# A change to a kernel

A Trainium2 kernel in raw Bass. Each change is traced through the code before it is run; then its result is given, and at the end why.

## The inputs

The reference program's inputs, by name, type and shape:

~~~text
x: float32 [32, 64, 128]
ctx_1024: float32 [32, 1601, 128]
mask_BxS2_ik0: int32 [32, 1601]
mask_1x1xSxS2_bk1: bool [1, 1, 64, 1601]
mask_BxSxS2_bk1: bool [32, 64, 1601]
L0_xattn_Wq: float32 [128, 128]
L0_xattn_bq: float32 [128]
L0_xattn_Wk: float32 [128, 128]
L0_xattn_bk: float32 [128]
L0_xattn_Wv: float32 [128, 128]
L0_xattn_bv: float32 [128]
L0_attn_W_to: float32 [64, 128]
L0_attn_log_decay: float32 [32]
L0_attn_frequencies: float32 [32]
L0_attn_W_from: float32 [128, 64]
L0_attn_ln1_g: float32 [128]
L0_attn_ln1_b: float32 [128]
L0_attn_ln3_g: float32 [128]
L0_attn_ln3_b: float32 [128]
L0_attn_W_ffn1: float32 [512, 128]
L0_attn_b_ffn1: float32 [512]
L0_attn_W_ffn2: float32 [128, 512]
L0_attn_b_ffn2: float32 [128]
L0_ffn_Wg: float32 [128, 16]
L0_ffn_w1: float32 [16, 128, 512]
L0_ffn_w2: float32 [16, 512, 128]
L1_xattn_Wq: float32 [128, 128]
L1_attn_W_attn: float32 [128, 256]
L1_attn_b_attn: float32 [256]
L1_attn_W_k2: float32 [128, 128]
L1_attn_b_k2: float32 [128]
L1_attn_W_proj: float32 [128, 128]
L1_attn_b_proj: float32 [128]
L1_ffn_uzman_embeddings: float32 [8, 128]
L1_ffn_W1: float32 [8, 128, 512]
L1_ffn_b1: float32 [8, 512]
L1_ffn_W2: float32 [8, 512, 128]
L1_ffn_b2: float32 [8, 128]
L1_ffn_onbellek_durumu: float32 [8]
L2_xattn_W_q: float32 [128, 128]
L2_xattn_W_k: float32 [128, 128]
L2_xattn_W_v: float32 [128, 128]
L2_xattn_W_o: float32 [128, 128]
L2_attn_W_in: float32 [512, 128]
L2_attn_conv_w: float32 [256, 1, 4]
L2_attn_conv_b: float32 [256]
L2_attn_W_x: float32 [96, 256]
L2_attn_W_dt: float32 [256, 64]
L2_attn_b_dt: float32 [256]
L2_attn_log_A: float32 [256, 16]
L2_attn_D_param: float32 [256]
L2_attn_W_out: float32 [128, 256]
L2_attn_ln_w: float32 [128]
L2_attn_ln_b: float32 [128]
L2_ffn_W_base: float32 [128, 128]
L2_ffn_b_base: float32 [128]
L2_ffn_Wd1: float32 [8, 128, 32]
L2_ffn_bd1: float32 [8, 32]
L2_ffn_Wd2: float32 [8, 32, 128]
L2_ffn_bd2: float32 [8, 128]
L2_ffn_Wa_down: float32 [8, 128, 64]
L2_ffn_ba_down: float32 [8, 64]
L2_ffn_Wa_up: float32 [8, 64, 128]
L2_ffn_ba_up: float32 [8, 128]
L3_xattn_Wq: float32 [128, 128]
L3_xattn_bq: float32 [128]
L3_xattn_Wk: float32 [128, 128]
L3_xattn_bk: float32 [128]
L3_xattn_Wv: float32 [128, 128]
L3_xattn_bv: float32 [128]
L3_attn_w_qkv: float32 [384, 128]
L3_attn_w_out: float32 [128, 128]
L3_ffn_w_gate: float32 [352, 128]
L3_ffn_w_up: float32 [352, 128]
L3_ffn_w_down: float32 [128, 352]
~~~

## The kernel

This version passes the check below. Parts that the changes do not touch are left out, as marked.

~~~python
from contextlib import ExitStack
import numpy as np
import concourse.bass as bass
from concourse import mybir
F32 = mybir.dt.float32
BF16 = mybir.dt.bfloat16
I32 = mybir.dt.int32
U32 = mybir.dt.uint32
U8 = mybir.dt.uint8
ALU = mybir.AluOpType
ACT = mybir.ActivationFunctionType
AX = mybir.AxisListType
P = 128
B, S, D = 32, 64, 128
TOK = B * S
# ... lines 16 to 23 left out
class Steps:
    def __init__(self, sem, *parts):
        self.sem, self.where, self.order, self.next = sem, {}, [], 0
        base = 0
        for times, names, *copies in parts:
            for i, n in enumerate(names):
                assert n not in self.where, n
                self.where[n] = (base + i + 1, len(names))
            self.order += names * times
            base += times * len(names)
    def at(self, name, t=0):
        first, per = self.where[name]
        return self.sem, t * per + first
    def before(self, name, t, rounds=1):
        first, per = self.where[name]
        assert first - rounds * per >= 1, name
        return self.sem, t * per + (first - rounds * per)
    def did(self, name):
        assert self.order[self.next] == name, (self.order[self.next], name)
        self.next += 1
        return self.sem
class RoundSteps(Steps):
# ... lines 46 to 58 left out
    def did(self, name):
        sem, amount = self.inc(name)
        assert amount == 1, name
        return sem
# ... lines 63 to 81 left out
        self.core, self.nc, self.name, self.ctx = core, core.nc, name, ExitStack()
# ... lines 83 to 90 left out
    def sem(self, name):
        return self.ctx.enter_context(self.nc.semaphore(f"{self.name}_{name}"))
# ... lines 93 to 100 left out
        self.V = [name(n) for n in LN_STEPS_V + ["T2"] * turned]
# ... lines 102 to 108 left out
def ln_vector(c, dve, V, A, PE, tp, n=None):
# ... lines 110 to 123 left out
        at = slice(4 * i, 4 * i + 4)
# ... lines 125 to 145 left out
def ln_scalar(c, act, V, A, PE, tp, n=None):
# ... lines 147 to 180 left out
def ln_tensor(c, pe, V, A, PE, tp, n=None):
# ... lines 182 to 195 left out
        block = s.block()
        @block.sync
        def _(sp):
            sp.dma_start(c.x[:, :, :], a["x"].rearrange("(t p) d -> p t d", p=P)).then_inc(loaded, 16)
            sp.dma_start(c.ident[:, :], a["c_ident"]).then_inc(loaded, 16)
            sp.wait_ge(loaded, 32)
        @block.vector
        def _(dve):
            nc.vector.memset(c.eps[:, :], EPS).then_inc(eps_set, 1)
            dve.wait_ge(eps_set, 1)
# ... lines 206 to 208 left out
        block = s.block()
        @block.sync
        def _(sp):
            sp.dma_start(c.a["out"].rearrange("(t p) d -> p t d", p=P), c.x[:, :, :]).then_inc(stored, 16)
            sp.wait_ge(stored, 16)
# ... lines 214 to 245 left out
        V = RoundSteps(s.sem("vector_steps"), LN_V + [f"q{i}" for i in range(4)] + ["qbk", "xbv"],
                       [f"ctxT1{g}" for g in range(NG)] + ["oT"] + [f"pT{g}" for g in V_PT] + ["x", "rinv", "o"] +
                       ["masked", "nmax"])
# ... lines 249 to 255 left out
        block = s.block()
# ... lines 257 to 296 left out
        def _(pool):
            pool.wait_ge(*A.at("qk3"))
            def body(r, u, third):
                if not kind(r)[2]:
                    return
                if kind(r)[0]:
                    pool.wait_ge(*PE.at("scores", r - 2))
                if not indicated:
                    pool.wait_ge(mask_in[u], 32 * third + 32)
                    if kind(r)[1]:
                        pool.wait_ge(*A.at("shift", r - 1))
                nc.gpsimd.tensor_copy(qk1[:, u, :], qkT[:, bass.ds(P * r, P)]).then_inc(tile_made, 1)
                if not indicated:
                    nc.gpsimd.tensor_scalar(out_[:, :], mask[:, u, :], 0.0, None, ALU.is_equal).then_inc(out_made, 1)
            rounds(pool, body)
# ... lines 312 to 479 left out
def causal_cross_attention(c, name):
    with Stage(c, name) as s:
        nc, a = c.nc, c.a
        G = NT // 4
# ... lines 484 to 496 left out
        V = Steps(s.sem("vector_steps"), (1, LN_V), (G, ["keysT", "q", "masked", "max", "less", "rows", "rinv", "probs",
                                                        "oT", "x"]))
        A = Steps(s.sem("scalar_steps"), (1, LN_A), (G, ["keys", "qk", "exp", "probsT"]))
        PE = Steps(s.sem("tensor_steps"), (1, LN_P), (G, ["keysT", "q", "qk", "scores", "probsT", "oT", "out"]))
# ... lines 501 to 503 left out
        block = s.block()
        @block.sync
        def _(sp):
            sp.dma_start(w[:, :], a[f"{name}_Wq"]).then_inc(loaded, 16)
            sp.dma_start(wT[:, :], a[f"{name}_WqT"]).then_inc(loaded, 16)
            sp.dma_start(mask[:, :], a["c_pair_causal"]).then_inc(loaded, 16)
            for b in (0, 1):
                src = a["ctx"].rearrange("(t b) k d -> b k t d", b=2)[b, 0:S, :, :]
                sp.dma_start(keys_all[S * b:S * b + S, :, :], src).then_inc(loaded, 16)
        @block.tensor
        def _(pe):
# ... lines 515 to 517 left out
            for g in range(0, G):
# ... lines 519 to 544 left out
        def _(dve):
            ln_vector(c, dve, V, A, PE, tp)
            for g in range(0, G):
# ... lines 548 to 570 left out
        def _(act):
            ln_scalar(c, act, V, A, PE, tp)
            act.wait_ge(loaded, 80)
            for g in range(0, G):
                act.wait_ge(*PE.before("oT", g))
                nc.scalar.copy(keys[:, :, :], keys_all[:, bass.ds(4 * g, 4), :]).then_inc(A.did("keys"), 1)
                act.wait_ge(*PE.at("qk", g))
                nc.scalar.copy(qk[:, :], pqk[:, :]).then_inc(A.did("qk"), 1)
                act.wait_ge(*V.at("less", g))
                nc.scalar.activation(sc[:, :, :], sc[:, :, :], ACT.Exp).then_inc(A.did("exp"), 1)
                act.wait_ge(*PE.at("probsT", g))
                nc.scalar.copy(probsT[:, :, :], four(tp[1])).then_inc(A.did("probsT"), 1)
def of(tag, *names):
    return [f"{tag}_{n}" for n in names]
def self_attention(c, name):
    G = NT // 4
# ... lines 587 to 590 left out
    def groups_in(p):
        u = p - 6 * ((p // 6))
        return [(GROUP[u], p // 6 + AHEAD)] if 0 <= p and p // 6 + AHEAD < G else []
# ... lines 594 to 598 left out
    with Stage(c, name) as s:
# ... lines 600 to 605 left out
        qT, kT = (s.sb(n, [P, G, 512]) for n in ("qT", "kT"))
# ... lines 607 to 610 left out
        V = Steps(s.sem("vector_steps"), (1, LN_V))
        A = Steps(s.sem("scalar_steps"), (1, LN_A))
        PE = Steps(s.sem("tensor_steps"), (1, LN_P))
# ... lines 614 to 616 left out
        block = s.block()
        @block.sync
        def _(sp):
            sp.dma_start(w[:, :, :], a[f"{name}_w"].rearrange("n p d -> p n d")).then_inc(loaded, 16)
            sp.dma_start(cos[:, :], a["c_cos"]).then_inc(loaded, 16)
            sp.dma_start(sin[:, :], a["c_sin"]).then_inc(loaded, 16)
            sp.dma_start(h.eight[:, :], a["c_eight_heads"]).then_inc(loaded, 16)
            sp.dma_start(swap[:, :], a["c_swap"]).then_inc(loaded, 16)
            sp.dma_start(wo[:, :], a[f"{name}_wo"]).then_inc(loaded, 16)
        @block.gpsimd
        def _(pool):
            nc.gpsimd.memset(v[:, :, :, DH], 1.0).then_inc(filled, 1)
            nc.gpsimd.memset(v_swapped[:, :, :, DH], 1.0).then_inc(filled, 1)
            pool.wait_ge(loaded, 96)
            def add(kind, g):
                pool.wait_ge(*h.large.read((kind + "0", g)))
                pool.wait_ge(*h.large.read((kind + "1", g)))
                nc.gpsimd.tensor_tensor((kT if kind == "k" else qT)[:, g, :], straight[kind][g % 2][:, :], turned[kind][g % 2][:, :],
                                        ALU.add).then_inc(added[kind], 1)
            def spread(p):
                pool.wait_ge(added["k"], p // 4 + 1)
                rows_spread(c, pool, h, p, kT[:, p // 4, P * (p % 4):P * (p % 4) + P])
            add("k", 0)
            add("q", 0)
            spread(0)
            spread(1)
            add("k", 1)
            add("q", 1)
            for p in range(2, J):
                spread(p)
                if p in (3, 9):
                    add("k", 2 + p // 6)
                if p in (5, 11):
                    add("q", 2 + p // 6)
# ... lines 651 to 770 left out
def two_step_attention(c, name):
    G = NT // 4
# ... lines 773 to 779 left out
    def groups_in(p):
        return [(GROUP[p - 8 * g + 8], g) for g in range(1, G) if 0 <= p - 8 * g + 8 < len(GROUP)]
# ... lines 782 to 788 left out
    with Stage(c, name) as s:
# ... lines 790 to 797 left out
        qT, kT, k2T = (s.sb(n, [P, G, 512]) for n in ("qT", "kT", "k2T"))
# ... lines 799 to 804 left out
        V = Steps(s.sem("vector_steps"), (1, LN_V))
        A = Steps(s.sem("scalar_steps"), (1, LN_A))
        PE = Steps(s.sem("tensor_steps"), (1, LN_P))
        tp = [h.turn[:, 0, :], h.turn[:, 1, :]]
        block = s.block()
        eights = lambda m: m.rearrange("p (h d) -> p h d", d=DH)
        @block.sync
        def _(sp):
            sp.dma_start(causal[:, :], a["c_causal"]).then_inc(loaded, 16)
            sp.dma_start(strict[:, :], a["c_strict"]).then_inc(loaded, 16)
            sp.dma_start(h.eight[:, :], a["c_eight_heads"]).then_inc(loaded, 16)
            sp.dma_start(w[:, :, :], a[f"{name}_w"].rearrange("n p d -> p n d")).then_inc(loaded, 16)
            sp.dma_start(bias[:, :], a[f"{name}_bias"]).then_inc(loaded, 16)
            sp.dma_start(wp[:, :], a[f"{name}_W_proj"]).then_inc(loaded, 16)
            sp.dma_start(bp[:, :], a[f"{name}_b_proj"].broadcast_to([P, D])).then_inc(loaded, 16)
            sp.dma_start(gate[:, :], a["c_gate"]).then_inc(loaded, 16)
            sp.dma_start(swap[:, :], a["c_swap"]).then_inc(loaded, 16)
            sp.dma_start(shift[:, :], a["c_shift"]).then_inc(loaded, 16)
# ... lines 823 to 998 left out
def spectral_layer(c, name):
    F2 = P
    with Stage(c, name) as s:
# ... lines 1002 to 1028 left out
        V = Steps(s.sem("vector_steps"),
# ... lines 1030 to 1032 left out
        A = Steps(s.sem("scalar_steps"), (1, ["omega", "decay", "sine", "half"] + n1.A + n2.A + ["u1", "u3"] + n3.A),
                  (4, [f"g{i}" for i in range(4)]))
        PE = Steps(s.sem("tensor_steps"), (1, n2.P + [f"u{i}" for i in range(4)]), (S, ["step"], 2),
# ... lines 1036 to 1039 left out
        block = s.block()
        @block.sync
        def _(sp):
            sp.dma_start(raw[:, 0:1], a[f"{name}_decay"]).then_inc(loaded, 16)
            sp.dma_start(raw[:, 1:2], a[f"{name}_freq"]).then_inc(loaded, 16)
            sp.dma_start(halves[:, :], a["c_halves"]).then_inc(loaded, 16)
            sp.dma_start(freq[:, :], a["c_freq"]).then_inc(loaded, 16)
            sp.dma_start(cols[:, :], a[f"{name}_cols"]).then_inc(loaded, 16)
            sp.dma_start(wto[:, :], a[f"{name}_W_toT"]).then_inc(loaded, 16)
            sp.dma_start(wfrom[:, :], a[f"{name}_W_fromT"]).then_inc(loaded, 16)
            sp.dma_start(w1[:, :], a[f"{name}_W1T"]).then_inc(loaded, 16)
            sp.dma_start(b1[:, :], a[f"{name}_b1"]).then_inc(loaded, 16)
            sp.dma_start(w2[:, :, :], a[f"{name}_W2T"].rearrange("(c p) d -> p c d", p=P)).then_inc(loaded, 16)
            sp.dma_start(b2[:, :], a[f"{name}_b2"].broadcast_to([P, D])).then_inc(loaded, 16)
        @block.tensor
        def _(pe):
# ... lines 1056 to 1065 left out
            for k in range(0, S // 2):
                for u in (0, 1):
                    t = 2 * k + u
                    pe.wait_ge(*V.before("clip", t))
# ... lines 1070 to 1084 left out
            for i in range(0, 4):
                for k in range(4):
                    pe.wait_ge(*(A.at(f"g{k - 2}", i) if k >= 2 else A.before(f"g{k + 2}", i)))
# ... lines 1088 to 1090 left out
                pe.wait_ge(*V.before("x", i))
# ... lines 1092 to 1149 left out
        def _(act):
            act.wait_ge(loaded, 176)
            nc.scalar.activation(omega[:, :], raw[:, 1:2], ACT.Tanh).then_inc(A.did("omega"), 1)
            nc.scalar.activation(decay[:, :], raw[:, 0:1], ACT.Sigmoid).then_inc(A.did("decay"), 1)
            act.wait_ge(*A.at("omega"))
            nc.scalar.activation(sine[:, :], omega[:, :], ACT.Sin, scale=0.1).then_inc(A.did("sine"), 1)
            nc.scalar.activation(half[:, :], omega[:, :], ACT.Sin, scale=0.05).then_inc(A.did("half"), 1)
            ln_scalar(c, act, V, A, PE, tp, n1)
            ln_scalar(c, act, V, A, PE, tp, n2)
            for i in (1, 3):
                act.wait_ge(*PE.at(f"u{i}"))
                nc.scalar.copy(uT[:, 512 * i:512 * i + 512], big[0:F2, 1, :]).then_inc(A.did(f"u{i}"), 1)
            ln_scalar(c, act, V, A, PE, tp, n3)
            for i in range(0, 4):
                act.wait_ge(*PE.before("out", i))
                for k in range(4):
                    act.wait_ge(*PE.at(f"h{k}", i))
                    nc.scalar.activation(g[:, k, :], tp[k % 2], ACT.Gelu, bias=b1[:, k:k + 1]).then_inc(A.did(f"g{k}"), 1)
def capacity_experts(c, name):
    E, CAP, F = 16, TOK // 16, 512
    FC = F // P
    with Stage(c, name) as s:
# ... lines 1172 to 1202 left out
        V = Steps(s.sem("vector_steps"),
# ... lines 1204 to 1208 left out
        A = Steps(s.sem("scalar_steps"), (1, LN_A + ["exp", "sT1", "sT3"]), (E, ["relu"], 2))
        PE = Steps(s.sem("tensor_steps"), (1, LN_P + ["logits", "counts"] + [f"sT{i}" for i in range(4)]),
# ... lines 1211 to 1215 left out
        block = s.block()
# ... lines 1217 to 1239 left out
        def _(pool):
            pool.wait_ge(*V.at("to"))
            pool.wait_ge(zeroed, 16)
            for t in range(NT):
                nc.gpsimd.indirect_dma_start(dispatched, bass.IndirectOffsetOnAxis(ap=to[:, t:t + 1], axis=0), c.xn[:, t, :], None,
                                             bounds_check=TOK - 1, oob_is_err=False).then_inc(sent, 16)
            pool.wait_ge(*V.at("frm"))
            pool.wait_ge(stored, 16)
            for t in range(NT):
                nc.gpsimd.indirect_dma_start(got[:, t, :], None, results, bass.IndirectOffsetOnAxis(ap=frm[:, t:t + 1], axis=0),
                                             bounds_check=TOK - 1, oob_is_err=False).then_inc(fetched, 16)
        @block.tensor
        def _(pe):
# ... lines 1253 to 1273 left out
            for e2 in range(0, E // 2):
                for u in (0, 1):
# ... lines 1276 to 1281 left out
                    pe.wait_ge(*V.before("out", e, 2))
# ... lines 1283 to 1359 left out
        def _(act):
            ln_scalar(c, act, V, A, PE, tp)
            act.wait_ge(*V.at("less"))
            nc.scalar.activation(ex[:, :, :], ex[:, :, :], ACT.Exp).then_inc(A.did("exp"), 1)
            for i in (1, 3):
                act.wait_ge(*PE.at(f"sT{i}"))
                nc.scalar.copy(slotsT[:, 512 * i:512 * i + 512], tp[1]).then_inc(A.did(f"sT{i}"), 1)
            for e2 in range(0, E // 2):
                for u in (0, 1):
                    e = 2 * e2 + u
                    act.wait_ge(*PE.at("h", e))
                    nc.scalar.activation(hT[:, u, :, :].rearrange("p c k -> p (c k)"), ph[:, u, :], ACT.Relu)\
                        .then_inc(A.did("relu"), 1)
def routed_experts(c, name):
    E, F = 8, 512
    FC = F // P
    with Stage(c, name) as s:
# ... lines 1377 to 1405 left out
        V = Steps(s.sem("vector_steps"), (1, ["ones", "bonus"] + LN_V + ["emb2"] + ROUTE + ["wT0", "wT2"] +
                                          [f"b2_{i}" for i in range(4)]), (E, [f"x{i}" for i in range(4)], 2))
        A = Steps(s.sem("scalar_steps"), (1, LN_A + ["sq", "tn", "te", "exp", "wT1", "wT3"]),
                  (E, ["b1e"] + [f"g{i}{k}" for i in range(4) for k in range(FC)], 2))
        PE = Steps(s.sem("tensor_steps"), (1, LN_P + ["sim", "te"] + [f"wT{i}" for i in range(4)] + [f"b2_{i}" for i in range(4)]),
# ... lines 1411 to 1414 left out
        block = s.block()
        @block.sync
        def _(sp):
            sp.dma_start(emb[:, :], a[f"{name}_embT"]).then_inc(loaded, 16)
            sp.dma_start(te[:, :], a[f"{name}_bonus"].broadcast_to([P, E])).then_inc(loaded, 16)
            sp.dma_start(iota[:, :, :], a["c_eight"]).then_inc(loaded, 16)
            sp.dma_start(b1[:, :, :], a[f"{name}_b1"]).then_inc(loaded, 16)
            sp.dma_start(b2[:, :], a[f"{name}_b2"]).then_inc(loaded, 16)
            def load(e, u):
                sp.dma_start(w1[:, u, :], a[f"{name}_W1"][bass.ds(e, 1), :, :].rearrange("a d f -> (a d) f"))\
                    .then_inc(w_in[u], 16)
                sp.dma_start(w2[:, u, :, :], a[f"{name}_W2"][bass.ds(e, 1), :, :].rearrange("a (c p) d -> p (a c) d", p=P))\
                    .then_inc(w_in[u], 16)
            load(0, 0)
            load(1, 1)
            for e2 in range(1, E // 2):
                for u in (0, 1):
                    sp.wait_ge(*PE.at("out3", 2 * e2 + u - 2))
                    load(2 * e2 + u, u)
        @block.tensor
        def _(pe):
# ... lines 1436 to 1461 left out
            for e2 in range(0, E // 2):
                for u in (0, 1):
                    e = 2 * e2 + u
                    pe.wait_ge(w_in[u], 32 * e2 + 32)
                    for i in range(4):
                        for k in range(FC):
                            if i or u:
                                pe.wait_ge(*A.at(f"g{i - 1}{k}" if i else f"g3{k}", e if i else e - 1))
                            else:
                                pe.wait_ge(*A.before(f"g3{k}", e))
# ... lines 1472 to 1474 left out
                        pe.wait_ge(*(V.at(f"x{i - 2}", e) if i >= 2 else V.before(f"x{i + 2}", e)))
# ... lines 1476 to 1481 left out
        def _(dve):
# ... lines 1483 to 1541 left out
            nc.vector.tensor_tensor(part2[:, :, :], hit2[:, :, :], wt[:, :, 1:2].broadcast_to([P, NT, E]), ALU.mult)\
                .then_inc(V.did("part2"), 1)
            dve.wait_ge(*V.at("part2"))
            nc.vector.tensor_tensor(weights[:, :, :], part1[:, :, :], part2[:, :, :], ALU.add).then_inc(V.did("weights"), 1)
            for i in (0, 2):
                dve.wait_ge(*PE.at(f"wT{i}"))
                nc.vector.tensor_copy(weightsT[:, 512 * i:512 * i + 512], tp[0][0:E, :]).then_inc(V.did(f"wT{i}"), 1)
            for i in range(4):
                dve.wait_ge(*PE.at(f"b2_{i}"))
                xs = c.x[:, 4 * i:4 * i + 4, :].rearrange("p i d -> p (i d)")
                nc.vector.tensor_tensor(xs, po[:, i % 2, :], xs, ALU.add).then_inc(V.did(f"b2_{i}"), 1)
            dve.wait_ge(*V.at("b2_3"))
            for e2 in range(0, E // 2):
                for u in (0, 1):
                    e = 2 * e2 + u
                    for i in range(4):
                        dve.wait_ge(*V.before(f"x{i}", e))
                        dve.wait_ge(*PE.at(f"out{i}", e))
                        for j in range(4):
                            xs = c.x[:, 4 * i + j, :]
                            last = nc.vector.scalar_tensor_tensor(out=xs, in0=po[:, i % 2, P * j:P * j + P],
                                                                  scalar=weights[:, 4 * i + j, bass.ds(e, 1)], in1=xs,
                                                                  op0=ALU.mult, op1=ALU.add)
                        last.then_inc(V.did(f"x{i}"), 1)
        @block.scalar
        def _(act):
            ln_scalar(c, act, V, A, PE, tp)
            act.wait_ge(*V.at("ln_xn3"))
            act.wait_ge(*A.at("ln_xn3"))
            nc.scalar.activation(c.sq[:, :, :], c.xn[:, :, :], ACT.Square).then_inc(A.did("sq"), 1)
            act.wait_ge(*V.at("tn"))
            nc.scalar.activation(tn[:, :], tn[:, :], ACT.Sqrt).then_inc(A.did("tn"), 1)
            act.wait_ge(*V.at("te"))
            nc.scalar.activation(te[:, :], te[:, :], ACT.Sqrt).then_inc(A.did("te"), 1)
            act.wait_ge(*V.at("gap"))
            nc.scalar.activation(ex[:, :], gap[:, :], ACT.Exp).then_inc(A.did("exp"), 1)
            for i in (1, 3):
                act.wait_ge(*PE.at(f"wT{i}"))
                nc.scalar.copy(weightsT[:, 512 * i:512 * i + 512], tp[1][0:E, :]).then_inc(A.did(f"wT{i}"), 1)
            for e2 in range(0, E // 2):
                for u in (0, 1):
                    e = 2 * e2 + u
                    act.wait_ge(*A.before("g33", e))
                    nc.scalar.copy(b1e[:, u, :], b1[:, bass.ds(e, 1), :].rearrange("p a k -> p (a k)")).then_inc(A.did("b1e"), 1)
                    act.wait_ge(*A.at("b1e", e))
                    for i in range(4):
                        for k in range(FC):
                            if k == 0:
                                act.wait_ge(*(PE.at(f"out{i - 2}", e) if i >= 2 else PE.before(f"out{i + 2}", e)))
                            act.wait_ge(*PE.at(f"h{i}{k}", e))
                            nc.scalar.activation(g[:, i % 2, k, :], ph[:, k, :], ACT.Gelu, bias=b1e[:, u, k:k + 1]).then_inc(A.did(f"g{i}{k}"), 1)
def selective_scan_layer(c, name):
    N, R, HALF = 16, 64, 2
    DT_MIN, DT_MAX = 0.001, 0.1
    with Stage(c, name) as s:
        nc, a = c.nc, c.a
        cols = s.sb("cols", [P, 2])
        win = s.sb("win", [P, 4 * D])
        taps, cb = s.sb("taps", [P, HALF, 4]), s.sb("cb", [P, HALF])
        wx, wdt = s.sb("wx", [P, HALF, R + 2 * N]), s.sb("wdt", [R, HALF * P])
        bdt, dp = s.sb("bdt", [P, HALF]), s.sb("dp", [P, HALF])
        la, na = s.sb("la", [P, HALF, N]), s.sb("na", [P, HALF, N])
        wo = s.sb("wo", [P, HALF, D])
        zeros = s.sb("zeros", [P, P])
        hT = s.sb("hT", [P, TOK])
        xi = s.sb("xi", [P, HALF, TOK])
        zs = s.sb("zs", [P, HALF, TOK])
        cv = s.sb("u", [P, HALF, TOK])
        dt = s.sb("dt", [P, HALF, TOK])
        xbc = s.sb("xbc", [R + 2 * N, TOK])
        bb, cc = s.sb("bb", [P, 2, TOK]), s.sb("cc", [P, 2, TOK])
        da, db = s.sb("da", [P, HALF, TOK]), s.sb("db", [P, HALF, TOK])
        hs = [[db[:, 0, :], db[:, 1, :]], [c.sq[:, :, :].rearrange("p t d -> p (t d)"), hT[:, :]]]
        ps = s.ps("all", [P, 8, 512])
        loaded, stored = s.sem("loaded"), s.sem("stored")
        b_in, c_in = [s.sem("b_in0"), s.sem("b_in1")], [s.sem("c_in0"), s.sem("c_in1")]
        n1 = Norm(c, turned=False)
        n2 = Norm(c, "in", c.xn, xi[:, 0, :].rearrange("p (t d) -> p t d", d=D), hT, cols[:, 0:1], cols[:, 1:2], of="ln")
        quads = [(hf, i) for hf in range(HALF) for i in range(4)]
        V = Steps(s.sem("vector_steps"),
# ... lines 1622 to 1632 stand in the diff
        tp = [ps[:, 6 + i, :] for i in (0, 1)]
        seq = lambda m: m.rearrange("p (b q) -> p b q", q=S)
        block = s.block()
        @block.sync
        def _(sp):
            for dst, src in ((cols[:, :], a[f"{name}_cols"]), (win[:, :], a[f"{name}_W_inT"]),
                             (taps[:, :, :], a[f"{name}_conv_w"].rearrange("(h p) k -> p h k", p=P)),
                             (wx[:, :, :], a[f"{name}_W_xT"].rearrange("(h p) n -> p h n", p=P)),
                             (wdt[:, :], a[f"{name}_W_dtT"]), (la[:, :, :], a[f"{name}_log_A"].rearrange("(h p) n -> p h n", p=P)),
                             (wo[:, :, :], a[f"{name}_W_outT"].rearrange("(h p) n -> p h n", p=P)),
                             (cb[:, :], a[f"{name}_vecs"][0]), (bdt[:, :], a[f"{name}_vecs"][1]), (dp[:, :], a[f"{name}_vecs"][2])):
                sp.dma_start(dst, src).then_inc(loaded, 16)
            sp.wait_ge(*V.at("xbc2"))
            sp.wait_ge(*A.at("xbc3"))
            sp.dma_start(a["scratch_rows"], xbc[R:R + 2 * N, :]).then_inc(stored, 16)
            sp.wait_ge(stored, 16)
            def load(n, u):
                sp.dma_start(bb[:, u, :], a["scratch_rows"][bass.ds(n, 1), :].broadcast_to([P, TOK])).then_inc(b_in[u], 16)
                sp.dma_start(cc[:, u, :], a["scratch_rows"][bass.ds(n + N, 1), :].broadcast_to([P, TOK])).then_inc(c_in[u], 16)
            load(0, 0)
# ... lines 1653 to 1659 stand in the diff
            ln_tensor(c, pe, V, A, PE, tp, n2)
            pe.wait_ge(*V.at("in_T2"))
            pe.wait_ge(*A.at("in_T3"))
            pe.wait_ge(loaded, 160)
            order = [(blk, i) for pair in (0, 1) for i in range(4) for blk in (pair, 2 + pair)]
            for n, (blk, i) in enumerate(order):
                if n >= 4:
                    pe.wait_ge(*(V.at(f"xi{(n - 4) // 2}") if blk < 2 else A.at(f"z{(n - 4) // 2}")))
                nc.tensor.matmul(ps[:, (0 if blk < 2 else 2) + i % 2, :], win[:, P * blk:P * blk + P], hT[:, 512 * i:512 * i + 512],
                                 start=True, stop=True).then_inc(PE.did(f"in{n}"), 1)
            pe.wait_ge(*A.at("u1"))
            for i in range(4):
                if i >= 2:
                    pe.wait_ge(*(A if i % 2 else V).at(f"xbc{i - 2}"))
                for hf in range(HALF):
                    last = nc.tensor.matmul(ps[0:R + 2 * N, 4 + i % 2, :], wx[:, hf, :], cv[:, hf, 512 * i:512 * i + 512],
                                            start=(hf == 0), stop=(hf == 1))
                last.then_inc(PE.did(f"xbc{i}"), 1)
            pe.wait_ge(*V.at("xbc2"))
            pe.wait_ge(*A.at("xbc3"))
            for n, (hf, i) in enumerate(quads):
                if n >= 4:
                    pe.wait_ge(*V.at(f"pre{n - 4}"))
                nc.tensor.matmul(ps[:, n % 4, :], wdt[:, P * hf:P * hf + P], xbc[0:R, 512 * i:512 * i + 512],
                                 start=True, stop=True).then_inc(PE.did(f"dt{n}"), 1)
            pe.wait_ge(*V.at("dt"))
            for b in range(8):
                nc.tensor.matmul(ps[:, b, :], zeros[:, :], cv[:, 0, 0:512], start=True, stop=False, skip_group_check=True)
            for n2_ in range(0, N // 2):
# ... lines 1689 to 1695 stand in the diff
                        last.then_inc(PE.did(f"y{hf}"), 1)
            for b in range(8):
                last = nc.tensor.matmul(ps[:, b, :], zeros[:, :], cv[:, 0, 0:512], start=False, stop=True, skip_group_check=True)
            last.then_inc(PE.did("ysum"), 1)
            pe.wait_ge(*V.at("gate1"))
            for i in range(4):
                for j in range(4):
                    t = 4 * i + j
                    for hf in range(HALF):
# ... lines 1705 to 1719 stand in the diff
            dve.wait_ge(*A.at("la"))
            nc.vector.tensor_scalar(na[:, :, :], la[:, :, :], -1.0, None, ALU.mult).then_inc(V.did("na"), 1)
            nc.vector.memset(da[:, :, :], 0.0).then_inc(V.did("da0"), 1)
            ln_vector(c, dve, V, A, PE, tp, n1)
            ln_vector(c, dve, V, A, PE, tp, n2)
            order = [(hf, i) for hf in (0, 1) for i in range(4)]
            for n, (hf, i) in enumerate(order):
                dve.wait_ge(*PE.at(f"in{2 * n}"))
                nc.vector.tensor_copy(xi[:, hf, 512 * i:512 * i + 512], ps[:, i % 2, :]).then_inc(V.did(f"xi{n}"), 1)
            dve.wait_ge(*V.at("xi7"))
            for hf in range(HALF):
                x3, u3 = seq(xi[:, hf, :]), seq(cv[:, hf, :])
                nc.vector.tensor_scalar(cv[:, hf, :], xi[:, hf, :], taps[:, hf, 3:4], cb[:, hf:hf + 1], ALU.mult, ALU.add)\
                    .then_inc(V.did(f"cv{hf}3"), 1)
                for k in (2, 1, 0):
                    m = 3 - k
                    dve.wait_ge(*V.at(f"cv{hf}{k + 1}"))
                    nc.vector.scalar_tensor_tensor(out=u3[:, :, m:S], in0=x3[:, :, 0:S - m], scalar=taps[:, hf, k:k + 1],
                                                   in1=u3[:, :, m:S], op0=ALU.mult, op1=ALU.add).then_inc(V.did(f"cv{hf}{k}"), 1)
            for i in (0, 2):
                dve.wait_ge(*PE.at(f"xbc{i}"))
                nc.vector.tensor_copy(xbc[:, 512 * i:512 * i + 512], ps[0:R + 2 * N, 4, :]).then_inc(V.did(f"xbc{i}"), 1)
            for n, (hf, i) in enumerate(quads):
                dve.wait_ge(*PE.at(f"dt{n}"))
                nc.vector.tensor_scalar(dt[:, hf, 512 * i:512 * i + 512], ps[:, n % 4, :], bdt[:, hf:hf + 1], 0.0, ALU.add, ALU.min)\
                    .then_inc(V.did(f"pre{n}"), 1)
            dve.wait_ge(*A.at("ln"))
            nc.vector.tensor_scalar(dt[:, :, :], dt[:, :, :], DT_MIN, DT_MIN, ALU.add, ALU.max).then_inc(V.did("low"), 1)
            dve.wait_ge(*V.at("low"))
            nc.vector.tensor_scalar(dt[:, :, :], dt[:, :, :], DT_MAX, None, ALU.min).then_inc(V.did("dt"), 1)
            dve.wait_ge(*V.at("dt"))
            nc.vector.tensor_tensor(xi[:, :, :], dt[:, :, :], cv[:, :, :], ALU.mult).then_inc(V.did("dtu"), 1)
            for n2_ in range(0, N // 2):
# ... lines 1753 to 1766 stand in the diff
                                               in1=ps[:, 4 * hf:4 * hf + 4, :].rearrange("p i n -> p (i n)"),
                                               op0=ALU.mult, op1=ALU.add).then_inc(V.did(f"skip{hf}"), 1)
                dve.wait_ge(*V.at(f"skip{hf}"))
                nc.vector.tensor_tensor(xi[:, hf, :], db[:, hf, :], zs[:, hf, :], ALU.mult).then_inc(V.did(f"gate{hf}"), 1)
            nc.vector.tensor_tensor(c.x[:, :, :], c.x[:, :, :], c.xn[:, :, :], ALU.add).then_inc(V.did("res"), 1)
            dve.wait_ge(*V.at("res"))
            for i in range(4):
                dve.wait_ge(*PE.at(f"out{i}"))
                xs = c.x[:, 4 * i:4 * i + 4, :].rearrange("p i d -> p (i d)")
                nc.vector.tensor_tensor(xs, ps[:, i, :], xs, ALU.add).then_inc(V.did(f"x{i}"), 1)
        @block.scalar
        def _(act):
            act.wait_ge(loaded, 160)
            nc.scalar.activation(la[:, :, :], la[:, :, :], ACT.Exp).then_inc(A.did("la"), 1)
            ln_scalar(c, act, V, A, PE, tp, n1)
            ln_scalar(c, act, V, A, PE, tp, n2)
            for n, (hf, i) in enumerate(quads):
                act.wait_ge(*PE.at(f"in{2 * n + 1}"))
                nc.scalar.activation(zs[:, hf, 512 * i:512 * i + 512], ps[:, 2 + i % 2, :], ACT.Silu).then_inc(A.did(f"z{n}"), 1)
            for hf in range(HALF):
                act.wait_ge(*V.at(f"cv{hf}0"))
                nc.scalar.activation(cv[:, hf, :], cv[:, hf, :], ACT.Silu).then_inc(A.did(f"u{hf}"), 1)
            for i in (1, 3):
                act.wait_ge(*PE.at(f"xbc{i}"))
                nc.scalar.copy(xbc[:, 512 * i:512 * i + 512], ps[0:R + 2 * N, 5, :]).then_inc(A.did(f"xbc{i}"), 1)
            act.wait_ge(*V.at("pre7"))
            nc.scalar.activation(dt[:, :, :], dt[:, :, :], ACT.Exp).then_inc(A.did("e"), 1)
            act.wait_ge(*A.at("e"))
            nc.scalar.activation(dt[:, :, :], dt[:, :, :], ACT.Ln, bias=1.0).then_inc(A.did("ln"), 1)
            act.wait_ge(*V.at("dt"))
            for n2_ in range(0, N // 2):
                for u in (0, 1):
                    n = 2 * n2_ + u
                    for hf in range(HALF):
                        act.wait_ge(*V.before(f"scan{hf}", n))
                        nc.scalar.activation(seq(da[:, hf, :])[:, :, 1:S], seq(dt[:, hf, :])[:, :, 1:S], ACT.Exp,
                                             scale=na[:, hf, bass.ds(n, 1)]).then_inc(A.did(f"da{hf}"), 1)
def chosen_adapters(c, name):
    E, HID, R = 8, 32, 64
    with Stage(c, name) as s:
        nc, a = c.nc, c.a
        wd1, bd1 = s.sb("wd1", [P, 2 * P]), s.sb("bd1", [P, 2])
        wd2, bd2 = s.sb("wd2", [P, 2, D]), s.sb("bd2", [P, E])
        wad, bad = s.sb("wad", [P, 4 * P]), s.sb("bad", [P, 4])
        wau, bau = s.sb("wau", [P, 4, D]), s.sb("bau", [E, D])
        wb, bb = s.sb("wb", [P, D]), s.sb("bb", [P, D])
        rank, diag = s.sb("rank", [P, E, B]), s.sb("diag", [E, E])
        ones = s.sb("ones", [P, P])
        hid = s.sb("hid", [P, 2, 512])
        diff, sq = s.sb("diff", [P, 2, 512]), s.sb("sq", [P, 2, 512])
        loss = s.sb("loss", [P, E, B])
        full = s.sb("full", [P, E, B])
        least, vote, most = s.sb("least", [P, B]), s.sb("vote", [P, E, B]), s.sb("most", [P, B])
        hot = s.sb("hot", [P, E, B])
        mask = s.sb("mask", [P, 4, B])
        own, hot8 = s.sb("own", [E, E, B]), s.sb("hot8", [E, B])
        xg, hg = s.sb("xg", [P, 512]), s.sb("hg", [E, 512])
        ad, adm = s.sb("ad", [P, 4, 512]), s.sb("adm", [P, 4, 512])
        turn = s.ps("turn", [P, 2, 512])
        ps = s.ps("ps", [P, 6, 512])
        loaded = s.sem("loaded")
        V = Steps(s.sem("vector_steps"), (1, LN_V + ["ones", "bb"]),
                  (4, sum([[f"diff{e}", f"loss{e}"] for e in range(E)], [])),
                  (1, ["full", "least", "vote", "votes", "most", "hot", "mask0", "mask1", "own", "hot8"]),
                  (4, ["hg"] + [f"adm{k}" for k in range(4)] + ["x"]))
        A = Steps(s.sem("scalar_steps"), (1, LN_A), (4, ["hid0", "hid1"] + [f"sq{e}" for e in range(E)]),
                  (4, ["xg"] + [f"ad{k}" for k in range(4)]))
        PE = Steps(s.sem("tensor_steps"), (1, LN_P), (4, ["hid0", "hid1"] + [f"rec{e}" for e in range(E)]),
                   (1, ["full"]), (4, [f"ad{k}" for k in range(4)] + ["out"]))
        tp = [turn[:, i, :] for i in (0, 1)]
        seq = lambda m: m.rearrange("p (b q) -> p b q", q=S)
        block = s.block()
        @block.sync
        def _(sp):
            for dst, src in ((wd1, "wd1"), (bd1, "bd1"), (bd2, "bd2"), (wad, "wad"), (bad, "bad"), (bau, "bau"), (wb, "wb")):
                sp.dma_start(dst[:, :], a[f"{name}_{src}"]).then_inc(loaded, 16)
            sp.dma_start(wd2[:, :, :], a[f"{name}_wd2"].rearrange("(c p) d -> p c d", p=P)).then_inc(loaded, 16)
            sp.dma_start(wau[:, :, :], a[f"{name}_wau"].rearrange("(c p) d -> p c d", p=P)).then_inc(loaded, 16)
            sp.dma_start(bb[:, :], a[f"{name}_bb"].broadcast_to([P, D])).then_inc(loaded, 16)
            sp.dma_start(rank[:, :, :], a["c_rank"]).then_inc(loaded, 16)
            sp.dma_start(diag[:, :], a["c_ident"][0:E, 0:E]).then_inc(loaded, 16)
        @block.tensor
        def _(pe):
# ... lines 1850 to 1853 left out
            for i in range(0, 4):
                pe.wait_ge(*A.before("sq7", i))
# ... lines 1856 to 1858 left out
                for e in range(E):
                    if e % 4 == 0:
                        pe.wait_ge(*A.at(f"hid{e // 4}", i))
                    pe.wait_ge(*(V.at(f"diff{e - 4}", i) if e >= 4 else V.before(f"diff{e + 4}", i)))
# ... lines 1863 to 1869 left out
            for i in range(0, 4):
                for k in range(4):
                    pe.wait_ge(*A.before(f"ad{k}", i))
# ... lines 1873 to 1884 left out
        def _(dve):
# ... lines 1886 to 1894 left out
            for i in range(0, 4):
                for e in range(E):
                    dve.wait_ge(*(A.at(f"sq{e - 2}", i) if e >= 2 else A.before(f"sq{e + 6}", i)))
# ... lines 1898 to 1927 left out
            for i in range(0, 4):
                dve.wait_ge(*V.before("x", i))
# ... lines 1930 to 1940 left out
        def _(act):
            ln_scalar(c, act, V, A, PE, tp)
            act.wait_ge(loaded, 192)
            for i in range(0, 4):
                act.wait_ge(*V.before("loss7", i))
                for k in (0, 1):
                    act.wait_ge(*PE.at(f"hid{k}", i))
                    nc.scalar.activation(hid[:, k, :], ps[:, k, :], ACT.Relu, bias=bd1[:, k:k + 1]).then_inc(A.did(f"hid{k}"), 1)
                for e in range(E):
                    if e >= 2:
                        act.wait_ge(*V.at(f"loss{e - 2}", i))
                    act.wait_ge(*V.at(f"diff{e}", i))
                    nc.scalar.activation(sq[:, e % 2, :], diff[:, e % 2, :], ACT.Square).then_inc(A.did(f"sq{e}"), 1)
            for i in range(0, 4):
                act.wait_ge(*V.before("x", i))
                nc.scalar.copy(xg[:, :], c.xnT[:, bass.ds(512 * i, 512)]).then_inc(A.did("xg"), 1)
                for k in range(4):
                    act.wait_ge(*PE.at(f"ad{k}", i))
                    nc.scalar.activation(ad[:, k, :], ps[:, k, :], ACT.Relu, bias=bad[:, k:k + 1]).then_inc(A.did(f"ad{k}"), 1)
# ... lines 1960 to 2009 left out
    I = 352
# ... lines 2011 to 2028 left out
        V = RoundSteps(s.sem("vector_steps"), of("w", *Q_V) + ["wgT", "wdT"] + Norm(c, turned=False).V + of("x", *Q_V) + ["xT0", "xT2"],
                       of("h", *Q_V) + ["h0", "h1", "hT0", "hT2", "h2", "x", "h3"])
# ... lines 2031 to 2036 left out
        block = s.block()
# ... lines 2038 to 2043 left out
        def _(sp):
            sp.dma_start(w[:, :], a[f"{name}_w"]).then_inc(loaded, 16)
# ... lines 2046 to 2165 left out
def many_head_cross_attention(c, name):
# ... lines 2167 to 2174 left out
    with Stage(c, name) as s:
# ... lines 2176 to 2199 left out
        V = Steps(s.sem("vector_steps"), (1, ["set"] + LN_V + [f"q{i}" for i in range(4)]))
        A = Steps(s.sem("scalar_steps"), (1, LN_A + ["capT"]))
        PE = Steps(s.sem("tensor_steps"), (1, LN_P + [f"q{i}" for i in range(4)] + ["capT"]))
# ... lines 2203 to 2237 left out
        block = s.block()
        @block.sync
        def _(sp):
            for dst, src in ((wq, "wq"), (wk, "wk"), (wv, "wv"), (wo, "wo")):
                sp.dma_start(dst[:, :], a[f"{name}_{src}"]).then_inc(loaded, 16)
            sp.dma_start(own_dims[:, :], a["c_own_dims"]).then_inc(loaded, 16)
            sp.dma_start(delta[:, :], a["c_delta"]).then_inc(loaded, 16)
            sp.dma_start(four[:, :], a["c_heads"]).then_inc(loaded, 16)
            for h in (0, 1):
                sp.dma_start(mask[S * h:S * h + S, :], a["mask_all"]).then_inc(loaded, 16)
            for n in range(B):
                u = n % 2
                if n >= 2:
                    sp.wait_ge(prep_done, prep_at["T", n - 2, 3])
                sp.dma_start(ctx[:, u, 0:KC - 1, :], a["ctx"][n, 0:(KC - 1) * P, :].rearrange("(j p) d -> p j d", p=P))\
                    .then_inc(ctx_in[u], 16)
                sp.dma_start(ctx[0:KREST, u, KC - 1, :], a["ctx"][n, (KC - 1) * P:KEYS, :]).then_inc(ctx_in[u], 16)
        @block.gpsimd
        def _(pool):
            nc.gpsimd.memset(ones_b[:, :], 1.0).then_inc(filled, 1)
            for u in range(3):
                nc.gpsimd.memset(v[u][:, :, :, :], 1.0).then_inc(filled, 1)
            nc.gpsimd.memset(parts[:, :, :, :], 0.0).then_inc(filled, 1)
            pool.wait_ge(loaded, 144)
            def own_queries(n):
                if n >= 3:
                    pool.wait_ge(scored, 2 * ROUND * (n - 2))
                nc.gpsimd.tensor_tensor(qb[n % 3][:, :, :], qT[:, S * n:S * n + S].unsqueeze(1).broadcast_to([P, 4, S]),
                                        four[:, :].unsqueeze(2).broadcast_to([P, 4, S]), ALU.mult).then_inc(qb_made, 1)
            pool.wait_ge(*V.at("q3"))
            for n in range(3):
                own_queries(n)
            for n in range(3, B):
                own_queries(n)
# ... lines 2272 to 2756 left out
~~~

## The check

Each version is built for the chip and then run in the instruction-level simulator with its race detector on. The run must end, and the outputs must be finite and agree with the reference within bounds. A version can fail by a data race, a semaphore race, a deadlock, NaN or inf, wrong values, a read of memory that it has not written, or a refusal by the build. The simulator fills memory that was never written with NaN and refuses most reads of bytes that still belong to an earlier tile.

## Change 1, to the kernel above

~~~diff
--- before.py
+++ after.py
@@ -1622,11 +1622,10 @@
                   (1, ["zeros", "na", "da0"] + n1.V + n2.V + [f"xi{n}" for n in range(8)] +
                    [f"cv{hf}{k}" for hf in range(HALF) for k in (3, 2, 1, 0)] + ["xbc0", "xbc2"] +
                    [f"pre{n}" for n in range(8)] + ["low", "dt", "dtu"]),
-                  (N, ["db0", "scan0", "db1", "scan1"], 2), (1, ["skip0", "gate0", "skip1", "gate1", "res"] + [f"x{i}" for i in range(4)]))
+                  (N, ["db0", "scan0", "hc0", "db1", "scan1", "hc1"], 2), (1, ["skip0", "gate0", "skip1", "gate1", "res"] + [f"x{i}" for i in range(4)]))
         A = Steps(s.sem("scalar_steps"),
                   (1, ["la"] + n1.A + n2.A + [f"z{n}" for n in range(8)] + ["u0", "u1", "xbc1", "xbc3", "e", "ln"]),
                   (N, ["da0", "da1"], 2))
-        G = Steps(s.sem("gpsimd_steps"), (N, ["hc0", "hc1"], 2))
         PE = Steps(s.sem("tensor_steps"),
                    (1, n2.P + [f"in{n}" for n in range(16)] + [f"xbc{i}" for i in range(4)] + [f"dt{n}" for n in range(8)]),
                    (N, ["y0", "y1"], 2), (1, ["ysum"] + [f"out{i}" for i in range(4)]))
@@ -1653,7 +1652,7 @@
             load(1, 1)
             for n2_ in range(1, N // 2):
                 for u in (0, 1):
-                    sp.wait_ge(*G.at("hc1", 2 * n2_ + u - 2))
+                    sp.wait_ge(*V.at("hc1", 2 * n2_ + u - 2))
                     load(2 * n2_ + u, u)
         @block.tensor
         def _(pe):
@@ -1689,7 +1688,7 @@
                 for u in (0, 1):
                     n = 2 * n2_ + u
                     for hf in range(HALF):
-                        pe.wait_ge(*G.at(f"hc{hf}", n))
+                        pe.wait_ge(*V.at(f"hc{hf}", n))
                         for i in range(4):
                             last = nc.tensor.matmul(ps[:, 4 * hf + i, :], c.ident[:, :], hs[u][hf][:, 512 * i:512 * i + 512],
                                                     start=False, stop=False, skip_group_check=True)
@@ -1705,15 +1704,6 @@
                         last = nc.tensor.matmul(ps[:, i, P * j:P * j + P], xi[:, hf, P * t:P * t + P], wo[:, hf, :],
                                                 start=(hf == 0), stop=(hf == 1))
                 last.then_inc(PE.did(f"out{i}"), 1)
-        @block.gpsimd
-        def _(pool):
-            for n2_ in range(0, N // 2):
-                for u in (0, 1):
-                    n = 2 * n2_ + u
-                    pool.wait_ge(c_in[u], 16 * n2_ + 16)
-                    for hf in range(HALF):
-                        pool.wait_ge(*V.at(f"scan{hf}", n))
-                        nc.gpsimd.tensor_tensor(hs[u][hf], hs[u][hf], cc[:, u, :], ALU.mult).then_inc(G.did(f"hc{hf}"), 1)
         @block.vector
         def _(dve):
             nc.vector.memset(zeros[:, :], 0.0).then_inc(V.did("zeros"), 1)
@@ -1753,14 +1743,16 @@
                 for u in (0, 1):
                     n = 2 * n2_ + u
                     dve.wait_ge(b_in[u], 16 * n2_ + 16)
+                    dve.wait_ge(c_in[u], 16 * n2_ + 16)
                     for hf in range(HALF):
                         dve.wait_ge(*PE.before(f"y{hf}", n, 2))
-                        dve.wait_ge(*V.before("scan1", n))
                         nc.vector.tensor_tensor(hs[u][hf], xi[:, hf, :], bb[:, u, :], ALU.mult).then_inc(V.did(f"db{hf}"), 1)
                         dve.wait_ge(*V.at(f"db{hf}", n))
                         dve.wait_ge(*A.at(f"da{hf}", n))
                         nc.vector.tensor_tensor_scan(hs[u][hf], da[:, hf, :], hs[u][hf], 0.0, ALU.mult, ALU.add)\
                             .then_inc(V.did(f"scan{hf}"), 1)
+                        dve.wait_ge(*V.at(f"scan{hf}", n))
+                        nc.vector.tensor_tensor(hs[u][hf], hs[u][hf], cc[:, u, :], ALU.mult).then_inc(V.did(f"hc{hf}"), 1)
             for hf in range(HALF):
                 dve.wait_ge(*PE.at("ysum"))
                 nc.vector.scalar_tensor_tensor(out=db[:, hf, :], in0=cv[:, hf, :], scalar=dp[:, hf:hf + 1],
~~~

### Trace

1. The diff, in its order.
 - V's repeated part grows from four names to six, adding "hc0" and "hc1" after each scan; semaphore G and its steps go.
 - SP's gate for `load` waits on V's "hc1" in place of G's.
 - PE's wait before the `y` matmuls uses V's "hc{hf}".
 - The gpsimd block goes, with its waits on `c_in[u]` and on V's "scan{hf}".
 - The vector loop gains a wait on `c_in[u]`, loses `dve.wait_ge(*V.before("scan1", n))`, and gains a wait on "scan{hf}" and a multiply of `hs[u][hf]` by `cc[:, u, :]`.

2. Step counts. Let b be V's count after the first part, whose last three names are "low", "dt", "dtu"; so "dt" is b-1 and "dtu" is b. In round n the values are db0 = b+6n+1, scan0 +2, hc0 +3, db1 +4, scan1 +5, hc1 +6. The vector loop calls `did` in the order db0, scan0, hc0, db1, scan1, hc1, which matches the list. "skip0" follows at b+97. The assertion in `did` holds, and `before` stays above 1 because b includes dozens of steps.

3. ACT's waits. `V.before(f"scan{hf}", n)` gives scan0 of round n-1 for n >= 1. At n = 0 it gives b+2-6 = b-4 and b+5-6 = b-1. ACT has already waited for "dt" = b-1, and its first `da` write needs only the "da0" memset and the finished `dt`. For n = 1 the value is b+2, which is scan0 of round 0, the last reader of `da[:, 0, :]`. These are sound.

4. SP's gate. For round 2 (u = 0) SP waits for V at "hc1" round 0 = b+6. By then db0 and db1 have been waited for through "db0" and "db1", and hc1 is the last reader of `cc[:, 0, :]`. The hc0 increment must also be in the total of b+6. `bb` and `cc` can be overwritten. For round 15 the gate is round 13, the same slot. `c_in[u]` and `b_in[u]` each rise to 16 for n = 0 and 32 for n = 2; the vector waits for 16 precede hc1 of round 0, and SP waits on hc1 before the next load, so those waits are ordered with later increments.

5. PE and vector. PE waits for hc{hf} of round n and vector's db{hf} of round n waits for `PE.before(f"y{hf}", n, 2)`, the y of round n-2. In round 2 db0 overwrites `hs[0][0]` after y0 of round 0, which itself followed hc0 of round 0. Loads of round n+2 follow hc1 of round n, and da of round n follows the scan of round n-1. Each edge points backward, so no cycle appears.

6. The new multiply. Both inputs and output are [P, TOK] F32 in SBUF on VectorE, all starting at partition 0. It follows the scan on the same buffer, and `dve.wait_ge(*V.at(f"scan{hf}", n))` closes that dependence. `cc` is covered by the new wait on `c_in[u]`. Its next neighbour, db1 (or db0 of the next round), writes a different buffer: `hs[u][1]` after `hs[u][0]`, and `hs[1-u][0]` after `hs[u][1]`.

7. The removed wait: `dve.wait_ge(*V.before("scan1", n))`. For n >= 1 it named scan1 of the previous round; now hc1 of that round has waited for it. What did it name at n = 0? In the old numbering scan1 is b+4 and per is 4, so the value is b: exactly "dtu". So it was the wait on the step just ahead of the loop.

8. Does db0 of round 0 need "dtu"? The step ahead is `nc.vector.tensor_tensor(xi[:, :, :], dt[:, :, :], cv[:, :, :], ALU.mult).then_inc(V.did("dtu"), 1)`, which writes all of `xi`. The first db0 is `nc.vector.tensor_tensor(hs[u][hf], xi[:, hf, :], bb[:, u, :], ALU.mult)`, which reads `xi[:, 0, :]`. This is a read after write on one engine. The Trainium skill (VectorE: DVE Perf Modes) states that the drain between two vector instructions does not make a same-engine read-after-write safe: with no semaphore between consecutive operations, the tail of the written tile was read stale.

9. Does any other wait between them close it?
 - `dve.wait_ge(b_in[0], 16)` and `dve.wait_ge(c_in[0], 16)` follow DMAs that SP issues after "xbc2" and "xbc3", far earlier than "dtu".
 - `PE.before("y0", 0, 2)`: y0 is the PE base+1 with per 2, so the value is base+1-4 = base-3, a "dt" matmul of the projection, finished before `pre7`.
 - `dve.wait_ge(*V.at("dt"))` stands ahead of "dtu" and is b-1.
 - `V.at("db0", 0)` = b+1 and the wait on A stand after db0 has been issued.
 None of these implies that "dtu" has completed. No vector instruction stands between the two either; only waits do.

10. Remaining places. db1 of round 0 reads `xi[:, 1, :]`, but the wait for "db0" at b+1 needs the dtu increment too, so it is covered. After the loop, skip0 waits for "ysum", which follows every y and so every hc; `db` and `xi` are then free. Removing the gpsimd block leaves no printed use of G.

11. Forecast. Counts, slots and the cross-engine handshakes hold. The one open place is db0 of round 0 reading `xi[:, 0, :]` with nothing that orders it after "dtu". It is present on every schedule, and the race detector should report it as unordered accesses to `xi` before any later comparison of values.

Verdict before the run: it fails with a data race (chance of passing: 5 in 100).

### Result

The version failed with a data race.

~~~text
RaceCondition: Single-core race (core 0)
READ(L2_attn_xi) without proper synchronization with prior op WRITE(L2_attn_xi) which is DVE instruction #5876, but this READ is only synchronized with DVE instructions through #5875.
Prior Instruction I-30602 : DVE TensorTensor wait:S[L2_attn_vector_steps]>=72 out=[dt.float32@L2_attn_xi_set:[[4096, 128], [1, 4096]]] in=[dt.float32@L2_attn_dt_set:[[4096, 128], [1, 4096]], dt.float32@L2_attn_u_set:[[4096, 128], [1, 4096]]] op=AluOpType.mult  update:S[L2_attn_vector_steps]++1
Current Instruction I-30606 : DVE TensorTensor wait:S[L2_attn_tensor_steps]>=29 out=[dt.float32@L2_attn_db_set:[[4096, 128], [1, 2048]]] in=[dt.float32@L2_attn_xi_set:[[4096, 128], [1, 2048]], dt.float32@L2_attn_bb_set:[[4096, 128], [1, 2048]]] op=AluOpType.mult  update:S[L2_attn_vector_steps]++1
~~~

## Trying a fix

Steps 7 to 9 found it. I-30602 is "dtu" (DVE #5876); its own wait, `vector_steps` >= 72, is "dt", so "dtu" is 73. I-30606 is db0 of round 0; its `tensor_steps` >= 29 is `PE.before("y0", 0, 2)`, leaving DVE known only through #5875.

~~~diff
--- before.py
+++ after.py
@@ -1740,4 +1740,5 @@
             dve.wait_ge(*V.at("dt"))
             nc.vector.tensor_tensor(xi[:, :, :], dt[:, :, :], cv[:, :, :], ALU.mult).then_inc(V.did("dtu"), 1)
+            dve.wait_ge(*V.at("dtu"))
             for n2_ in range(0, N // 2):
                 for u in (0, 1):
~~~

The wait for 73 stands before the loop, so both halves of `xi` are complete before any db reads them. It adds no step and no cycle, because "dtu" is already issued and needs nothing later. Later rounds are ordered by the waits on "db", "scan" and the `y` matmuls. The remaining risk is a second fault, hidden so far, in the moved multiply or its handshakes with SP and PE; the recount shows none. Chance of passing: 94 in 100.

The patched version passed the check.

The run confirms that one wait for "dtu" cures the fault and that no second fault lay behind it for the check; the patched version was not run on a chip. The patch adds only the order that was missing: later rounds still go without the deleted wait, and the multiply stays on VectorE. It gives up issuing the first "db0" before "dtu" completes. No other printed place lost its order with the deleted wait.

## Why change 1 failed

The rule is the message's: a read must be synchronized with the earlier write even on one engine. Before the change, the `before` wait on "scan1" gave that order in round 0.

Harm on a chip is unclear and not run: the stale data measured for a tensor lay in the writer's last columns, whereas "db0" reads the first 2048 of 4096, and "db1", which reads the rest, waits for "db0" at 74.

The trace in hindsight. Step 7 decided the case by working out what the deleted wait was worth at n = 0, and steps 8 and 9, which found that nothing else covers the first "db0", hold.

Step 8 leans on the measurement of a stale tail without noting that "db0" does not read the tail of `xi`, so that measurement alone does not show harm on a chip. Step 3 says that ACT's first `da` write needs only the "da0" memset and `dt`, but it also reads `na` as its scale; "na" comes before "dt" in V's steps, so the wait for "dt" covers it too.

The patched version, which differs from the failing one by a single wait, settles for the check the doubts closed in steps 3 to 6 and 10: ACT's waits, the load gate, the buffer reuse and the new multiply.

To carry over. When a change deletes or renumbers a `before` wait, work out its value for the first round: it may name the last step ahead of the loop and be the only order between that step's write and the loop's first read, even on one engine.
